# A change to a kernel

A Trainium2 kernel in raw Bass. Each change is traced through the code before it is run; then its result is given, and at the end why.

## The inputs

From the reference program:

~~~python
kernel_name = 'mk_adaln_d2_jaxref_r8_abd6d9'
~~~

The reference program's inputs, by name, type and shape:

~~~text
L0_attn_x: float32 [1, 1024, 256]
L0_attn_Wq: float32 [2048, 256]
L0_attn_Wk: float32 [512, 256]
L0_attn_Wv: float32 [512, 256]
L0_attn_Wo: float32 [256, 2048]
L0_attn_q_scale: float32 [128]
L0_attn_k_scale: float32 [128]
L0_ffn_w_gate: float32 [256, 64]
L0_ffn_w_shared_up: float32 [256, 128]
L0_ffn_w_shared_down: float32 [64, 256]
L0_ffn_w_up: float32 [64, 256, 64]
L0_ffn_w_down: float32 [64, 32, 256]
L0_c: float32 [1, 256]
L0_wmod: float32 [256, 1536]
L1_attn_log_A_diag: float32 [128]
L1_attn_B_mat: float32 [128, 256]
L1_attn_C_mat: float32 [256, 128]
L1_attn_D_vec: float32 [256]
L1_attn_ln_w: float32 [256]
L1_attn_ln_b: float32 [256]
L1_ffn_gate_weight: float32 [8, 256]
L1_ffn_gate_up_proj: float32 [8, 1024, 256]
L1_ffn_down_proj: float32 [8, 256, 512]
L1_c: float32 [1, 256]
L1_wmod: float32 [256, 1536]
~~~

## The kernel

This version passes the check below. Parts that the changes do not touch are left out, as marked.

~~~python
import concourse.bass as bass
from concourse import mybir
from contextlib import ExitStack
F32 = mybir.dt.float32
F32R = mybir.dt.float32r
BF16 = mybir.dt.bfloat16
I32 = mybir.dt.int32
U32 = mybir.dt.uint32
ALU = mybir.AluOpType
ACT = mybir.ActivationFunctionType
AX = mybir.AxisListType
P = 128
T, D = 1024, 256
NT = T // P
KC = D // P
NG, HPG, HD = 4, 4, 128
# ... lines 17 to 22 left out
QKV = HPG * HD + 2 * HD
# ... lines 24 to 29 left out
MASKED = -1e30
EPS_Q = 1e-6
EPS_LN = 1e-5
RSQRT_SEED = float(0x5F3759DF)
NEWTON = 3
# ... lines 35 to 37 left out
PHASE = 4 * HPG
PVLAG = 6
# ... lines 40 to 42 left out
FIRST = -12
# ... lines 44 to 48 left out
SPREAD = 136
UNITS = 2 * (1 + IT0)
# ... lines 51 to 56 stand in the diff
NUNITS = 3
ROTATING = (4, 5, 7)
# ... lines 59 to 77 left out
                out.append((k, u, 4 * u, min(4, blocks(k) - 4 * u)))
    return out
# ... lines 80 to 86 stand in the diff
                out.append(("kv", 4 * half + t))
            if s == every * t + 1:
                out.append(("q", 4 * half + t))
            if s == every * t + 3:
                out.append(("qt", 4 * half + t))
        if s == (11 if every == 1 else 14):
            out.append(("kt", half))
# ... lines 94 to 100 stand in the diff
    return None
def bank_plan():
    order, at, groups, needed, first_unit, whole_head = [], {}, 0, {}, {}, {}
    for n in range(FIRST, LAST):
        row = at.setdefault(n, [])
        def take(kind, index, detail=None):
# ... lines 107 to 116 left out
        for kind, index in projection_at(n):
# ... lines 118 to 125 left out
        for half in range(2):
# ... lines 127 to 146 left out
def program(nc, x_d, w_attn_d, w_out_d, qk_scale_d, gate0_d, ffn0_d, c_d, wmod_d, const_d,
            ssm_vec_d, bmat_d, cmat_d, lnwb_d, gate1_d, gate_up_d, down1_d, out_d, wt0_d, rows1_d, pairs1_d):
    ctx = ExitStack()
    def sem(name):
        return ctx.enter_context(nc.semaphore(name))
    def keep(name, shape, dt=F32):
        return ctx.enter_context(nc.sbuf_tensor(name, shape, dt))
    with ctx:
        x = keep("x", [P, NT, D])
        ident = keep("ident", [P, P])
# ... lines 157 to 163 left out
        modc = keep("modc", [P, 2, 8])
        opc = keep("opc", [P, 2, 8])
        csb = keep("csb", [P, 4, P])
        gates = keep("gates", [P, 4, D])
        one = keep("one", [P, 1])
        ccol = keep("ccol", [P, 4])
        cth = keep("cth", [P, 4])
        csil = keep("csil", [P, 4])
        qks = keep("qks", [P, 2])
        stat = keep("stat", [P, NT, 6])
        mv = keep("mv", [P, NT, 2])
        shift = keep("shift", [P, NT])
        rs_in = keep("rs_in", [P, NT * 5])
        rs_y = keep("rs_y", [P, NT * 5])
        rs_t = keep("rs_t", [P, NT * 5])
        def stage(*specs):
            with ExitStack() as s:
                return [s.enter_context(nc.sbuf_tensor(name, shape, dt)) for name, shape, dt in specs]
        (hT_hi, hT_lo) = stage(("hT_hi", [P, KC, T], F32R), ("hT_lo", [P, KC, T], F32R))
# ... lines 183 to 187 left out
        def weights(name, shape, dt=F32):
            return first_layer.enter_context(nc.sbuf_tensor(name, shape, dt))
        wqkv_hi = weights("wqkv_hi", [P, KC, QKV], F32R)
        (wqkv_raw,) = stage(("wqkv_raw", [P, KC, QKV], F32))
        (wqkv_lo,) = stage(("wqkv_lo", [P, KC, QKV], F32R))
        weights("under_wqkv", [P, KC, QKV])
        q_f = weights("q_f", [P, 2, HPG * HD])
        k_f = weights("k_f", [P, 4, HD])
        sq = weights("sq", [P, HPG * HD])
        sqk = weights("sqk", [P, HD])
        hT_a, xn_a, wmod, const, gmag, gsgn, grow = stage(
            ("hT_a", [P, KC, T], F32), ("xn_a", [P, NT, D], F32),
            ("wmod", [P, KC, 6 * D], F32), ("const", [P, 4 * P + 1], F32),
            ("gmag", [P, 2, D], F32), ("gsgn", [P, 2, D], F32), ("grow", [P, 2, D], F32))
        qT_hi, qT_lo = [], []
        for c in range(2):
            qT_hi.append(weights(f"qT_hi{c}", [P, HPG, 512], F32R))
            qT_lo.append(weights(f"qT_lo{c}", [P, HPG, 512], F32R))
        kT_hi = weights("kT_hi", [P, 3, 512], F32R)
        kT_lo = weights("kT_lo", [P, 3, 512], F32R)
        wo_hi = weights("wo_hi", [P, HPG, D], F32R)
        (wo_raw,) = stage(("wo_raw", [P, HPG, D], F32))
        (wo_lo,) = stage(("wo_lo", [P, HPG, D], F32R))
        weights("under_wo", [P, HPG, D])
        (v_hi, v_lo, prob, pT_hi, pT_lo, oT_hi, oT_lo, r_sb, o_f, mx, negb, rsum, rinv, rqs, gabs) = stage(
            ("v_hi", [P, 16, HD], F32R), ("v_lo", [P, 16, HD], F32R),
            ("prob", [P, 3, T], F32),
            ("pT_hi", [P, NUNITS, 4, 512], F32R), ("pT_lo", [P, NUNITS, 4, 512], F32R),
            ("oT_hi", [P, HPG, 512], F32R), ("oT_lo", [P, HPG, 512], F32R),
            ("r_sb", [P, 2, 512], F32), ("o_f", [P, 512], F32),
            ("mx", [P, 2], F32), ("negb", [P, 2], F32), ("rsum", [P, 2, 4], F32), ("rinv", [P, 2, 4], F32),
            ("rqs", [P, NT, HPG], F32), ("gabs", [P, 2, D], F32))
        (_, wmod1_t) = stage(("under_wmod1", [P, 28 * 256], F32), ("wmod1_t", [P, KC, 6 * D], F32))
        first_layer.close()
        HT = NT // 2
        xn_h = keep("xn_h", [P, HT, D])
        hT_h = keep("hT_h", [P, KC, 512])
        key = keep("key", [P, HT, E0])
# ... lines 226 to 237 left out
        w_sp, wbc, _, th, fa, fb, fc, hid_hi, hid_lo = stage(
# ... lines 239 to 267 left out
        x_b = keep("x_b", [P, NT, D])
        wmod1 = [wmod1_t[:, kc, :] for kc in range(KC)]
# ... lines 270 to 272 left out
        ps = ctx.enter_context(nc.psum_tensor("ps", [P, 8, 512], F32))
# ... lines 274 to 294 left out
        wbc_in = [sem(f"wbc_in{b}") for b in range(NC0)]
        w_high = sem("w_high")
        xg_in = [sem(f"xg_in{b}") for b in range(NXG)]
        yo_out = [sem(f"yo_out{b}") for b in range(NYO)]
        y_in = [sem(f"y_in{b}") for b in range(4)]
        (w1_loaded, rows_stored, chosen_ready, counted1, map_ready, mapped, slots_ready, owners_ready, xg_transposed,
         xgT_ready, gate_done, value_done, tanh1_done, fa1_done, hid1_done, hid_transposed, hidT_ready, expert_done,
         y_ready, y_summed) = [sem(n) for n in (
# ... lines 303 to 305 left out
        w_scaled = sem("w_scaled")
        one_ready = sem("one_ready")
        first_mod_loaded = sem("first_mod_loaded")
        rest_mod_loaded = sem("rest_mod_loaded")
        mod1_loaded = sem("mod1_loaded")
# ... lines 311 to 316 stand in the diff
        key_copied = sem("key_copied")
        x_kept = sem("x_kept")
        gates1_ready = sem("gates1_ready")
        x_shifted = sem("x_shifted")
        x_out = sem("x_out")
        def weighted_by(k):
            return 2 + k if k < IT0 else 3 + k
        def tiles_of(h):
            return range(4 * h, 4 * h + 4)
# ... lines 326 to 336 stand in the diff
            for g in range(NG):
                if g < NG - 1:
                    sp.wait_ge(projected, g * NT + NT)
                    sp.dma_start(wqkv_raw[:], w_attn_d[g + 1]).then_inc(wqkv_raw_in, 16)
                if g > 0:
                    sp.wait_ge(wo_done, g * 4)
                    sp.dma_start(wo_raw[:], w_out_d[g]).then_inc(wo_raw_in, 16)
            def load_weights(u):
                if u >= NW:
                    sp.wait_ge(down_done, u - NW + 1)
                sp.dma_start(w_raw[:, u % NW, 1, :], ffn0_d[u % (1 + IT0)]).then_inc(w_raw_in[u % NW], 16)
# ... lines 348 to 401 left out
        def _(pool):
            nc.gpsimd.memset(one[:], 1.0).then_inc(one_ready, 1)
            pool.wait_ge(one_ready, 1)
            def split(raw, hi, lo, raw_in, value, high, high_value, ready):
# ... lines 406 to 410 left out
                nc.gpsimd.tensor_tensor(lo, raw, hi, ALU.subtract).then_inc(ready, 1)
            def outputs_low(m):
                pool.wait_ge(oT_hi_done, m + 1)
                nc.gpsimd.tensor_tensor(oT_lo[:, m % HPG, :], o_f[:], oT_hi[:, m % HPG, :],
                                        ALU.subtract).then_inc(oT_lo_done, 1)
            def normalise_keys(half):
                pool.wait_ge(keys_copied, 4 * half + 4)
                pool.wait_ge(qk_norm_step, half * NORM_STEPS + NORM_STEPS - 1)
# ... lines 419 to 424 stand in the diff
                pool.wait_ge(wo_scaled, g + 1)
                split(wo_raw[:], wo_hi[:], wo_lo[:], wo_raw_in, 16 * g + 16, wo_high, g + 1, wo_ready)
# ... lines 427 to 431 left out
            def weights_low(u):
                b = u % NW
                pool.wait_ge(w_high, u + 1)
                nc.gpsimd.tensor_tensor(w_sp[:, b, 1, :], w_raw[:, b, 1, :], w_sp[:, b, 0, :],
                                        ALU.subtract).then_inc(w_ready, 1)
            def shifted_rows(h):
                pool.wait_ge(gates1_ready, 2)
                pool.wait_ge(x_kept, 2 * h + 2)
# ... lines 440 to 447 stand in the diff
                    if m >= 0:
                        outputs_low(m)
                normalise_keys(2 * g + 1)
                outputs_low(2 * HPG * g)
# ... lines 452 to 481 left out
            for b in range(NB1 + ahead):
# ... lines 483 to 489 left out
                if b >= ahead:
                    d = b - ahead
                    pool.wait_ge(y_ready, d + 1)
                    nc.gpsimd.indirect_dma_start(
                        out=pairs1_d, out_offset=bass.IndirectOffsetOnAxis(ap=pair_i[:, d:d + 1], axis=0),
                        in_=yo[:, d % NYO, :], in_offset=None, bounds_check=TOPK1 * T - 1, oob_is_err=False
# ... lines 496 to 504 stand in the diff
            nc.scalar.activation(before_b[:], const[:, 2 * P:3 * P], ACT.Copy)
# ... lines 506 to 523 stand in the diff
                                     bias=modc[:, layer, col + kc:col + kc + 1],
                                     scale=opc[:, layer, col + 2 + kc:col + 3 + kc]).then_inc(h_full, 1)
            def input_high(h, kc):
                act.wait_ge(h_full, 4 + 2 * h + kc + 1)
                nc.scalar.activation(hT_hi[:, kc, 512 * h:512 * h + 512], hT_h[:, kc, :], ACT.Copy).then_inc(h_hi, 1)
            rows1 = rows1_d.rearrange("(t p) d -> p t d", p=P)
            def store_rows(h, act_count):
                act.wait_ge(rows_normed, act_count)
                if h == 1:
                    act.wait_ge(ln_normed, NT + 4)
                act.dma_start(rows1[:, 4 * h:4 * h + 4, :], xn_r[:, 4 * h:4 * h + 4, :]).then_inc(rows_stored, 16)
            def normalise_rows(shifts, tiles, last=False):
# ... lines 536 to 542 stand in the diff
                                     scale=-1.0).then_inc(logits_exp, 1)
            def combine_out(h, bank):
# ... lines 545 to 547 left out
                nc.scalar.activation(wT[:], ps[0:E0, bank, :], ACT.Copy).then_inc(wT_ready, 1)
                act.wait_ge(wT_ready, h + 1)
                act.dma_start(wt0_d[:, 512 * h:512 * h + 512], wT[:]).then_inc(wT_stored, 16)
            def rows_into_sums(h):
                act.wait_ge(banks_marked, h + 1)
                for r in range(2):
                    nc.scalar.activation(ps[:, SUMS[h] + r, :],
                                         x[:, 4 * h + 2 * r:4 * h + 2 * r + 2, :].rearrange("p r d -> p (r d)"),
                                         ACT.Copy).then_inc(x_in_sum, 1)
            def keep_rows(h):
                act.wait_ge(sums_read, h + 1)
                for r in range(2):
                    nc.scalar.activation(x[:, 4 * h + 2 * r:4 * h + 2 * r + 2, :].rearrange("p r d -> p (r d)"),
                                         ps[:, SUMS[h] + r, :], ACT.Copy).then_inc(x_kept, 1)
            def weights_high(u):
                b = u % NW
                act.wait_ge(w_scaled, u + 1)
# ... lines 565 to 571 stand in the diff
                unit = UNIT_BASE[m] + u
                act.wait_ge(p_transposed, index + 1)
                if unit >= NUNITS:
                    act.wait_ge(pv_done, UNIT_FREE[unit - NUNITS])
                nc.scalar.activation(pT_hi[:, unit % NUNITS, 0:nb, qi * P:(qi + 1) * P],
                                     ps[:, ROTATING[place % 3], 0:nb * P].rearrange("p (j t) -> p j t", j=nb),
                                     ACT.Copy).then_inc(pT_hi_done, 1)
            def softmax_step(n):
# ... lines 580 to 585 left out
                nc.scalar.activation(prob[:, n % 3, 0:w],
                                     ps[:, pair:pair + 2, :].rearrange("p b k -> p (b k)")[:, 0:w], ACT.Exp,
                                     bias=negb[:, n % 2:n % 2 + 1], scale=rqs[:, 4 * c + qi, h:h + 1],
                                     accum_out=rsum[:, m % 2, qi:qi + 1]).then_inc(exp_done, 1)
            def keys_values(j, bank):
                act.wait_ge(kv_projected, j + 1)
                nc.scalar.activation(sqk[:], ps[:, bank, 0:HD], ACT.Square,
                                     accum_out=rs_in[:, 16 + j % 4:17 + j % 4]).then_inc(key_sums, 1)
                nc.scalar.activation(v_hi[:, j % 16, :], ps[:, bank, HD:2 * HD], ACT.Copy).then_inc(v_split, 1)
                act.wait_ge(key_sums, j + 1)
            def queries(j, bank):
# ... lines 597 to 600 left out
                if j >= 2:
                    act.wait_ge(q_transposed, j - 1)
# ... lines 603 to 608 stand in the diff
                                     ACT.Copy, scale=qks[:, 0:1]).then_inc(qT_hi_done, 1)
            def keys_high(half, bank):
                act.wait_ge(k_transposed, half + 1)
                nc.scalar.activation(kT_hi[:, half % 3, :], ps[:, bank, :], ACT.Copy,
                                     scale=qks[:, 1:2]).then_inc(kT_hi_done, 1)
            def spread_sums(m, bank):
# ... lines 615 to 617 left out
                nc.scalar.activation(r_sb[:, m % 2, :], ps[:, bank, :], ACT.Copy).then_inc(r_copied, 1)
            for n in range(FIRST, LAST):
# ... lines 620 to 624 left out
                for kind, index, detail, place in BANK_AT[n]:
# ... lines 626 to 636 left out
                    elif kind == "rows":
                        modulate(0, 0, 4, index, bank)
                        input_high(0, index)
                    elif kind == "route":
# ... lines 641 to 646 stand in the diff
                    normalise_rows(1, (0, 1))
                if n == 126:
                    normalise_rows(1, (2, 3))
                m = head_at(n, OLAG)
                if m is not None:
                    act.wait_ge(o_normed, m + 1)
                    if m >= HPG and m % HPG == 0:
                        act.wait_ge(wo_done, 2 * (m // HPG))
                    nc.scalar.activation(oT_hi[:, m % HPG, :], o_f[:], ACT.Copy).then_inc(oT_hi_done, 1)
            def half_tanh(u):
# ... lines 657 to 659 left out
                nc.scalar.activation(th[:, u % 2, :], ps[:, UPS[u % 2], :], ACT.Tanh, scale=0.5).then_inc(tanh_done, 1)
# ... lines 661 to 717 left out
            def tokens_in(b):
# ... lines 719 to 721 left out
                for kc in range(KC):
                    nc.scalar.activation(xgT[:, b % 2, kc, :], ps[:, 0, kc * P:(kc + 1) * P], ACT.Identity,
                                         bias=modc[:, 1, 4 + kc:5 + kc],
                                         scale=opc[:, 1, 6 + kc:7 + kc]).then_inc(xgT_ready, 1)
# ... lines 726 to 732 left out
            for b in range(NB1 + 1):
                if b < NB1:
# ... lines 735 to 737 left out
                    nc.scalar.activation(th1[:, b % 2, :], ps[:, 4 + b % 2, :], ACT.Tanh,
                                         scale=0.5).then_inc(tanh1_done, 1)
# ... lines 740 to 744 left out
        def _(dve):
            steps = [0]
            def link(ins):
                steps[0] += 1
                ins.then_inc(vec_step, 1)
                dve.wait_ge(vec_step, steps[0])
            def root_seed(s, link_):
                link_(nc.vector.tensor_scalar(rs_y[:, s].bitcast(I32), rs_in[:, s].bitcast(I32), -0.5, RSQRT_SEED,
                                              ALU.mult, ALU.add))
            def root_step(s, link_):
                v, y, t = rs_in[:, s], rs_y[:, s], rs_t[:, s]
                link_(nc.vector.tensor_tensor(t, y, y, ALU.mult))
                link_(nc.vector.scalar_tensor_tensor(t, t, -0.5, v, ALU.mult, ALU.mult))
                link_(nc.vector.scalar_tensor_tensor(y, t, 1.5, y, ALU.add, ALU.mult))
            def of(tiles):
                return slice(tiles[0], tiles[-1] + 1)
            def stats(src, tiles, ready=lambda t: None):
                for t in tiles:
                    ready(t)
                    ins = nc.vector.bn_stats(stat[:, t, :], src(t))
                return ins
            def variances(tiles):
                for t in tiles:
# ... lines 768 to 785 stand in the diff
                link(nc.vector.tensor_scalar(sign, sign, -1.0, None, ALU.add))
                link(nc.vector.scalar_tensor_tensor(size, rows, -1.0, rows, ALU.mult, ALU.max))
                link(nc.vector.scalar_tensor_tensor(gates[:, 2 * layer:2 * layer + 2, :], size, 0.25, sign,
                                                    ALU.max, ALU.mult))
            def input_low(count, src, kc, s):
                dve.wait_ge(h_hi, count)
# ... lines 792 to 821 stand in the diff
                ins.then_inc(qk_norm_step, 1)
                dve.wait_ge(qk_norm_step, norm_steps[0])
            def norm_part(half, part):
                v, y, t = rs_in[:, 0:20], rs_y[:, 0:20], rs_t[:, 0:20]
                if part == 0:
                    dve.wait_ge(key_sums, 4 * half + 4)
                    dve.wait_ge(square_sums, 4 * half + 4)
# ... lines 829 to 852 left out
            def probs_low(index, detail, place):
# ... lines 854 to 857 left out
                dst = (slice(None), unit % NUNITS, slice(0, nb), slice(qi * P, (qi + 1) * P))
                nc.vector.tensor_tensor(pT_lo[dst],
                                        ps[:, ROTATING[place % 3], 0:nb * P].rearrange("p (j t) -> p j t", j=nb),
                                        pT_hi[dst], ALU.subtract).then_inc(pT_lo_done, 1)
            def keys_values(j, bank):
# ... lines 863 to 865 left out
                nc.vector.tensor_copy(k_f[:, j % 4, :], ps[:, bank, 0:HD]).then_inc(keys_copied, 1)
                nc.vector.tensor_tensor(v_lo[:, j % 16, :], ps[:, bank, HD:2 * HD], v_hi[:, j % 16, :],
                                        ALU.subtract).then_inc(kv_copied, 1)
            def query_sums(j):
                dve.wait_ge(squares, j + 1)
                nc.vector.reduce_sum(rs_in[:, HPG * (j % 4):HPG * (j % 4) + HPG],
# ... lines 872 to 877 stand in the diff
                    qks[:, 0:1], qT_hi[c][:, :, t * P:(t + 1) * P], ALU.mult, ALU.subtract).then_inc(qT_lo_done, 1)
            def keys_low(half, bank):
                dve.wait_ge(kT_hi_done, half + 1)
                nc.vector.scalar_tensor_tensor(kT_lo[:, half % 3, :], ps[:, bank, :], qks[:, 1:2],
                                               kT_hi[:, half % 3, :], ALU.mult, ALU.subtract).then_inc(kT_lo_done, 1)
            def add_output(y, bank):
                dve.wait_ge(wo_done, y + 1)
                t0 = 2 * (y % 4)
                nc.vector.tensor_tensor(x[:, t0:t0 + 2, :], x[:, t0:t0 + 2, :],
                                        ps[:, bank, :].rearrange("p (r d) -> p r d", r=2), ALU.add).then_inc(y_added, 1)
# ... lines 888 to 924 left out
            for n in range(FIRST, LAST):
# ... lines 926 to 960 left out
                        capped_weights(0, bank)
# ... lines 962 to 980 stand in the diff
                if n == 122:
                    variances(tiles_of(0))
                if n == 123:
                    root_steps(tiles_of(0), 2)
# ... lines 985 to 1026 left out
            def scan(h):
                dve.wait_ge(a_step, 2)
                dve.wait_ge(u_done, h + 1)
                nc.vector.tensor_tensor_scan(hs[:, h * 512:h * 512 + 512], a_disc[:].to_broadcast([P, 512]),
                                             ps[:, SUMS[h], :], 0.0 if h == 0 else hs[:, 511:512], ALU.mult,
                                             ALU.add).then_inc(scanned, 1)
                dve.wait_ge(scanned, h + 1)
            def state_rows(h):
                for mc in range(KC):
                    dve.wait_ge(hc_done, 2 * h + mc + 1)
                    nc.vector.scalar_tensor_tensor(zT[:, mc, :], hT_h[:, mc, :], opd[:, mc:mc + 1],
                                                   ps[:, SUMS[h] + 1 - mc, :], ALU.mult, ALU.add).then_inc(z_ready, 1)
            def state_stats(h):
                link(stats(sums_of(h), tiles_of(h), lambda t: dve.wait_ge(z_transposed, 2 * h + (t % 4) // 2 + 1)))
            def state_weighted(h):
                for t in tiles_of(h):
                    ins = nc.vector.scalar_tensor_tensor(xn_h[:, t % 4, :], sums_of(h)(t), mv[:, t, 0:1], lnwb[:, 0, :],
                                                         ALU.subtract, ALU.mult)
                link(ins)
# ... lines 1046 to 1052 stand in the diff
                gate(u)
                if u == 0:
                    dve.wait_ge(y_added, 4 * NG)
                    link(stats(xt, tiles_of(1)))
                    variances(tiles_of(1))
# ... lines 1058 to 1212 left out
            for hf in range(2):
                for k in range(TOPK1):
                    dve.wait_ge(y_in[2 * hf + k], 16)
                    if k:
                        dve.wait_ge(y_summed, hf + 1)
                    for t in range(4 * hf, 4 * hf + 4):
                        ins = nc.vector.scalar_tensor_tensor(x[:, t, :], y_pair[k][:, t, :], wpair[:, k, t:t + 1],
                                                             x[:, t, :], ALU.mult, ALU.add)
                    ins.then_inc(x_out if k else y_summed, 1)
        @block.tensor
        def _(pe):
            def three(out, w_hi_, w_lo_, m_hi, m_lo, start, stop):
# ... lines 1225 to 1238 stand in the diff
                                              ident[:])
                ins.then_inc(ln_transposed, 1)
            def mod_columns(w, layer, bank, col, kinds):
                for i, kind in enumerate(kinds):
                    for mc in range(KC):
                        j = col + KC * i + mc
                        for kc in range(KC):
                            ins = nc.tensor.matmul(ps[:, bank, j:j + 1],
                                                   w[kc][:, kind * D + mc * P:kind * D + (mc + 1) * P],
                                                   csil[:, 2 * layer + kc:2 * layer + kc + 1],
                                                   start=(kc == 0), stop=(kc == KC - 1), skip_group_check=True)
                return ins
            def gate_rows(w, layer, bank):
                for i, kind in enumerate((2, 5)):
                    for kc in range(KC):
                        ins = nc.tensor.matmul(ps[:, bank, i * D:(i + 1) * D], csb[:, 2 * layer + kc, :],
                                               w[kc][:, kind * D:(kind + 1) * D],
                                               start=(kc == 0), stop=(kc == KC - 1), skip_group_check=True)
                return ins
            wmod0 = [wmod[:, kc, :] for kc in range(KC)]
            pe.wait_ge(c_ready, 1)
# ... lines 1260 to 1271 stand in the diff
                kind, index = BANK_ORDER[place - 3]
                if kind == "p":
# ... lines 1274 to 1284 left out
                elif kind == "rows":
                    pe.wait_ge(h_full, 4 + index + 1)
# ... lines 1287 to 1372 left out
            def up(u):
# ... lines 1374 to 1378 left out
                for v in range(2):
                    for kc in range(KC):
                        cols = slice((2 * kc + v) * P, (2 * kc + v + 1) * P)
# ... lines 1382 to 1384 left out
            def down(u):
# ... lines 1386 to 1389 left out
                for t in range(4):
                    tok = slice(t * P, (t + 1) * P)
                    ins = three(ps[:, SUMS[h] + t // 2, (t % 2) * D:(t % 2 + 1) * D], hid_hi[:, u % 2, tok],
                                hid_lo[:, u % 2, tok], w_sp[:, b, 0, 4 * P:], w_sp[:, b, 1, 4 * P:], False, False)
                ins.then_inc(down_done, 1)
# ... lines 1395 to 1406 stand in the diff
                    up(0)
                if 0 <= n < STEPS:
# ... lines 1409 to 1416 left out
                for kind, index, detail, place in BANK_AT[n]:
                    bank = ROTATING[place % 3]
# ... lines 1419 to 1428 stand in the diff
                        pe.wait_ge(q_copied, index + 1)
                        for h in range(HPG):
                            ins = nc.tensor.transpose(ps[:, bank, h * P:(h + 1) * P],
                                                      q_f[:, index % 2, h * HD:(h + 1) * HD], ident[:])
# ... lines 1433 to 1606 left out
def kernel(L0_attn_x, L0_attn_Wq, L0_attn_Wk, L0_attn_Wv, L0_attn_Wo, L0_attn_q_scale, L0_attn_k_scale,
# ... lines 1608 to 1618 left out
    for g in range(NG):
        rows = slice(g * HPG * HD, (g + 1) * HPG * HD)
        kv = slice(g * HD, (g + 1) * HD)
        cols = np.concatenate([a(L0_attn_Wq)[rows].T, a(L0_attn_Wk)[kv].T, a(L0_attn_Wv)[kv].T], axis=1)
# ... lines 1623 to 1638 left out
    const = np.concatenate([np.eye(P), np.where(n[None, :] > n[:, None], MASKED, 0.0), n[:, None] < n[None, :],
                            np.broadcast_to(n, (P, P)), n[:, None]], axis=1).astype(np.float32)
    ins = {
        "x": a(L0_attn_x).reshape(T, D),
        "w_attn": np.stack(w_attn), "w_out": np.stack(w_out),
        "qk_scale": np.stack([a(L0_attn_q_scale), a(L0_attn_k_scale)], axis=1),
        "gate0": k_on_partitions(a(L0_ffn_w_gate)), "ffn0": np.stack(ffn0),
        "c": np.concatenate([a(L0_c).reshape(KC, P).T, a(L1_c).reshape(KC, P).T], axis=1),
# ... lines 1647 to 1654 left out
    ins = {k: np.ascontiguousarray(v) for k, v in ins.items()}
# ... lines 1656 to 1664 left out
~~~

## The check

Each version is built for the chip and then run in the instruction-level simulator with its race detector on. The run must end, and the outputs must be finite and agree with the reference within bounds. A version can fail by a data race, a semaphore race, a deadlock, NaN or inf, wrong values, a read of memory that it has not written, or a refusal by the build. The simulator fills memory that was never written with NaN and refuses most reads of bytes that still belong to an earlier tile. The race detector takes semaphore waits and drains, with what follows from them, as order. Queue order serves between TensorE's matmuls and transposes, except in the row-tile case below; on another engine it does not order a compute instruction's write after an earlier compute instruction's read, whatever the distance. It also counts as data races, when nothing orders them, two engines on one PSUM bank and 32-partition quadrant, reads included; two matmuls from different row tiles of one tiling mode into one bank and quadrant; and two Pool instructions in which different Q7 cores both read or both write the same 16 partitions, the cores being counted from each operand's start partition. A wait on an engine's compute instruction covers its earlier compute instructions. Most reads of SBUF or PSUM bytes last written under another tensor's name are refused, padding included.

## Change 1, to the kernel above

~~~diff
--- before.py
+++ after.py
@@ -51,6 +51,9 @@
 NW = 7
 NC0 = 4
 SUMS = (0, 6)
+LNC = 20
+REST_LATE = 3
+INPUT_BANKS = ((1, 3), (3, 6))
 UPS = (2, 4)
 PIECES = [[[0], [1], [2, 3]], [[0, 1, 2, 3], [4, 5], [6, 7]]]
 NP = 3
@@ -80,7 +83,7 @@
 def projection_at(n):
     out = []
     for half in range(PHASES):
-        s = n - (FIRST if half == 0 else PHASE * (half - 1))
+        s = n - (FIRST if half == 0 else PHASE * (half - 1) + (REST_LATE if half == 1 else 0))
         every = 1 if half % 2 or half == 0 else 2
         for t in range(4):
             if s == every * t:
@@ -94,7 +97,7 @@
     return out
 def norm_part_at(n):
     for half in range(PHASES):
-        s = n - (FIRST if half == 0 else PHASE * (half - 1))
+        s = n - (FIRST if half == 0 else PHASE * (half - 1) + (REST_LATE if half == 1 else 0))
         part = s - (5 if half % 2 or half == 0 else 8)
         if 0 <= part < 5:
             return half, part
@@ -311,6 +314,12 @@
         mod_copied = sem("mod_copied")
         banks_marked = sem("banks_marked")
         x_in_sum = sem("x_in_sum")
+        c_loaded = sem("c_loaded")
+        scales_loaded = sem("scales_loaded")
+        x_rest_loaded = sem("x_rest_loaded")
+        gates0_ready = sem("gates0_ready")
+        cols_done = sem("cols_done")
+        cols_copied = sem("cols_copied")
         sums_read = sem("sums_read")
         shift_ready = sem("shift_ready")
         rows_normed = sem("rows_normed")
@@ -326,11 +335,11 @@
         block = ctx.enter_context(nc.Block())
         @block.sync
         def _(sp):
-            sp.dma_start(ccol[:], c_d).then_inc(setup_loaded, 16)
+            sp.dma_start(ccol[:], c_d).then_inc(c_loaded, 16)
+            sp.dma_start(wmod[:, :, 0:2 * D], wmod_d[:, 0, :, 0:2 * D]).then_inc(first_mod_loaded, 16)
             sp.dma_start(const[:], const_d).then_inc(setup_loaded, 16)
-            sp.dma_start(wmod[:, :, 0:2 * D], wmod_d[:, 0, :, 0:2 * D]).then_inc(first_mod_loaded, 16)
-            sp.dma_start(qks[:], qk_scale_d).then_inc(setup_loaded, 16)
             sp.dma_start(wqkv_raw[:], w_attn_d[0]).then_inc(wqkv_raw_in, 16)
+            sp.dma_start(qks[:], qk_scale_d).then_inc(scales_loaded, 16)
             sp.dma_start(wmod[:, :, 2 * D:], wmod_d[:, 0, :, 2 * D:]).then_inc(rest_mod_loaded, 16)
             sp.dma_start(wo_raw[:], w_out_d[0]).then_inc(wo_raw_in, 16)
             sp.dma_start(wmod1_t[:], wmod_d[:, 1, :, :]).then_inc(mod1_loaded, 16)
@@ -419,6 +428,7 @@
                 nc.gpsimd.tensor_tensor(k_f[:], k_f[:], rs_y[:, 16:20].unsqueeze(2).to_broadcast([P, 4, HD]),
                                         ALU.mult).then_inc(k_normed, 1)
             def output_weights(g):
+                pool.wait_ge(gates0_ready, 1)
                 pool.wait_ge(wo_raw_in, 16 * g + 16)
                 nc.gpsimd.tensor_tensor(wo_raw[:], wo_raw[:], gates[:, 0:1, :].to_broadcast([P, HPG, D]),
                                         ALU.mult).then_inc(wo_scaled, 1)
@@ -440,8 +450,9 @@
                 nc.gpsimd.tensor_tensor(x_b[:, 4 * h:4 * h + 4, :], x[:, 4 * h:4 * h + 4, :],
                                         lnwb[:, 1:2, :].to_broadcast([P, HT, D]), ALU.add).then_inc(x_shifted, 1)
             pool.wait_ge(wqkv_high, 1)
-            pool.wait_ge(ln_normed, NT)
-            nc.gpsimd.tensor_tensor(wqkv_lo[:], wqkv_raw[:], wqkv_hi[:], ALU.subtract).then_inc(wqkv_ready, 1)
+            for cols in (slice(HPG * HD, QKV), slice(0, HPG * HD)):
+                nc.gpsimd.tensor_tensor(wqkv_lo[:, :, cols], wqkv_raw[:, :, cols], wqkv_hi[:, :, cols],
+                                        ALU.subtract).then_inc(wqkv_ready, 1)
             normalise_keys(0)
             for g in range(NG):
                 for m in range(2 * HPG * g - 2, 2 * HPG * g):
@@ -496,9 +507,12 @@
                     ).then_inc(yo_out[d % NYO], 16)
         @block.scalar
         def _(act):
-            act.dma_start(x[:], x_d.rearrange("(t p) d -> p t d", p=P)).then_inc(x_loaded, 16)
-            act.wait_ge(setup_loaded, 48)
+            x_rows = x_d.rearrange("(t p) d -> p t d", p=P)
+            act.dma_start(x[:, 0:4, :], x_rows[:, 0:4, :]).then_inc(x_loaded, 16)
+            act.dma_start(x[:, 4:8, :], x_rows[:, 4:8, :]).then_inc(x_rest_loaded, 16)
+            act.wait_ge(c_loaded, 16)
             nc.scalar.activation(cth[:], ccol[:], ACT.Tanh, scale=0.5).then_inc(c_tanh, 1)
+            act.wait_ge(setup_loaded, 16)
             nc.scalar.activation(ident[:], const[:, 0:P], ACT.Copy)
             nc.scalar.activation(ident_b[:], const[:, 0:P], ACT.Copy)
             nc.scalar.activation(mask_b[:], const[:, P:2 * P], ACT.Copy)
@@ -506,18 +520,15 @@
             nc.scalar.activation(iota128[:], const[:, 3 * P:3 * P + NB1], ACT.Copy, scale=float(SLOTS1))
             nc.scalar.activation(row_id[:], const[:, 4 * P:4 * P + 1], ACT.Copy)
             nc.scalar.activation(iota[:], const[:, 3 * P:4 * P], ACT.Copy).then_inc(consts_ready, 1)
-            def modulate_input():
+            def modulate_input(hf, kc):
                 act.wait_ge(mod_ready, 1)
-                for hf in range(2):
-                    for kc in range(KC):
-                        b = 2 * hf + kc
-                        act.wait_ge(ln_transposed, b + 1)
-                        cols = hT_a[:, kc, hf * 512:hf * 512 + 512]
-                        nc.scalar.activation(cols, ps[:, 4 + b, :], ACT.Identity, bias=modc[:, 0, kc:kc + 1],
-                                             scale=opc[:, 0, 2 + kc:3 + kc]).then_inc(h_full, 1)
-                        act.wait_ge(h_full, b + 1)
-                        nc.scalar.activation(hT_hi[:, kc, hf * 512:hf * 512 + 512], cols,
-                                             ACT.Copy).then_inc(h_hi, 1)
+                b = 2 * hf + kc
+                act.wait_ge(ln_transposed, b + 1)
+                cols = hT_a[:, kc, hf * 512:hf * 512 + 512]
+                nc.scalar.activation(cols, ps[:, INPUT_BANKS[hf][kc], :], ACT.Identity, bias=modc[:, 0, kc:kc + 1],
+                                     scale=opc[:, 0, 2 + kc:3 + kc]).then_inc(h_full, 1)
+                act.wait_ge(h_full, b + 1)
+                nc.scalar.activation(hT_hi[:, kc, hf * 512:hf * 512 + 512], cols, ACT.Copy).then_inc(h_hi, 1)
             def modulate(k, layer, col, kc, bank):
                 act.wait_ge(ln_transposed, 4 + 2 * k + kc + 1)
                 nc.scalar.activation(hT_h[:, kc, :], ps[:, bank, :], ACT.Identity,
@@ -536,7 +547,7 @@
                 act.wait_ge(shift_ready, shifts)
                 for t in tiles:
                     nc.scalar.activation(xn_r[:, t, :] if last else xn_h[:, t % 4, :], x[:, t, :], ACT.Identity, bias=shift[:, t:t + 1],
-                                         scale=rs_y[:, t:t + 1]).then_inc(rows_normed, 1)
+                                         scale=rs_y[:, LNC + t:LNC + t + 1]).then_inc(rows_normed, 1)
             def inverse_sigmoids(h, bank):
                 act.wait_ge(logits_done, h + 1)
                 nc.scalar.activation(sig[:], ps[:, bank, 0:HT * E0].rearrange("p (t e) -> p t e", t=HT), ACT.Exp,
@@ -565,7 +576,8 @@
                 nc.scalar.activation(w_sp[:, b, 0, :], w_raw[:, b, 1, :], ACT.Copy).then_inc(w_high, 1)
             act.wait_ge(wqkv_raw_in, 16)
             nc.scalar.activation(wqkv_hi[:], wqkv_raw[:], ACT.Copy).then_inc(wqkv_high, 1)
-            modulate_input()
+            for kc in range(KC):
+                modulate_input(0, kc)
             def probs_high(index, detail, place):
                 k, u, j0, nb = detail
                 m, g, c, h, qi = step_of(k)
@@ -603,6 +615,8 @@
                 nc.scalar.activation(q_f[:, j % 2, :], ps[:, bank, :], ACT.Copy).then_inc(q_copied, 1)
             def queries_high(j, bank):
                 act.wait_ge(q_transposed, j + 1)
+                if j == 0:
+                    act.wait_ge(scales_loaded, 16)
                 c, t = divmod(j % NT, 4)
                 nc.scalar.activation(qT_hi[c][:, :, t * P:(t + 1) * P],
                                      ps[:, bank, :].rearrange("p (h t) -> p h t", h=HPG),
@@ -641,6 +655,8 @@
                         inverse_sigmoids(0, bank)
                     elif kind == "spread":
                         combine_out(0, bank)
+                if n in (1, 2):
+                    modulate_input(1, n - 1)
                 if 121 <= n < 124:
                     weights_high(n - 121)
                 if n == 125:
@@ -768,18 +784,20 @@
                     ins = nc.vector.bn_aggr(mv[:, t, :], stat[:, t, :])
                 link(ins)
                 s = of(tiles)
-                link(nc.vector.tensor_scalar(rs_in[:, s], mv[:, s, 1], EPS_LN, None, ALU.add))
-                root_seed(s, link)
+                link(nc.vector.tensor_scalar(rs_in[:, roots_of(tiles)], mv[:, s, 1], EPS_LN, None, ALU.add))
+                root_seed(roots_of(tiles), link)
+            def roots_of(tiles):
+                return slice(LNC + tiles[0], LNC + tiles[-1] + 1)
             def root_steps(tiles, k):
                 for _ in range(k):
-                    root_step(of(tiles), link)
+                    root_step(roots_of(tiles), link)
             def shifts(tiles):
                 s = of(tiles)
-                nc.vector.scalar_tensor_tensor(shift[:, s], mv[:, s, 0], -1.0, rs_y[:, s], ALU.mult,
+                nc.vector.scalar_tensor_tensor(shift[:, s], mv[:, s, 0], -1.0, rs_y[:, roots_of(tiles)], ALU.mult,
                                                ALU.mult).then_inc(shift_ready, 1)
             def normalise(src, dst, tiles):
                 for t in tiles:
-                    nc.vector.tensor_scalar(dst[:, t % dst.shape[1], :], src(t), mv[:, t, 0:1], rs_y[:, t:t + 1],
+                    nc.vector.tensor_scalar(dst[:, t % dst.shape[1], :], src(t), mv[:, t, 0:1], rs_y[:, LNC + t:LNC + t + 1],
                                             ALU.subtract, ALU.mult).then_inc(ln_normed, 1)
             def signed_gates(rows, sign, size, layer):
                 link(nc.vector.tensor_scalar(sign, rows, 0.0, 2.0, ALU.is_ge, ALU.mult))
@@ -792,30 +810,25 @@
                 nc.vector.tensor_tensor(hT_lo[:, kc, s], src, hT_hi[:, kc, s], ALU.subtract).then_inc(h_lo, 1)
             def prelude_low(h, kc):
                 input_low(4 + 2 * h + kc + 1, hT_h[:, kc, :], kc, slice(512 * h, 512 * h + 512))
-            dve.wait_ge(setup_loaded, 48)
             nc.vector.memset(ones_b[:], 1.0)
+            dve.wait_ge(c_loaded, 16)
             dve.wait_ge(c_tanh, 1)
             link(nc.vector.scalar_tensor_tensor(csil[:], cth[:], 1.0, ccol[:], ALU.add, ALU.mult))
             link(nc.vector.tensor_scalar(csil[:], csil[:], 0.5, None, ALU.mult))
             nc.vector.tensor_copy(csb[:], csil[:].unsqueeze(2).to_broadcast([P, 4, P])).then_inc(c_ready, 1)
+            def input_lows(hf):
+                for kc in range(KC):
+                    s = slice(hf * 512, hf * 512 + 512)
+                    input_low(2 * hf + kc + 1, hT_a[:, kc, s], kc, s)
             dve.wait_ge(x_loaded, 16)
-            link(stats(lambda t: x[:, t, :], range(NT)))
-            variances(range(NT))
-            root_steps(range(NT), NEWTON)
-            normalise(lambda t: x[:, t, :], xn_a, range(NT))
+            link(stats(lambda t: x[:, t, :], tiles_of(0)))
+            variances(tiles_of(0))
+            root_steps(tiles_of(0), NEWTON)
+            normalise(lambda t: x[:, t, :], xn_a, tiles_of(0))
             dve.wait_ge(mod_done, 1)
             nc.vector.tensor_copy(modc[:, 0, 0:4], ps[:, 0, 0:4])
             nc.vector.tensor_scalar(opc[:, 0, 0:4], ps[:, 0, 0:4], 1.0, None, ALU.add).then_inc(mod_ready, 1)
-            for hf in range(2):
-                for kc in range(KC):
-                    s = slice(hf * 512, hf * 512 + 512)
-                    input_low(2 * hf + kc + 1, hT_a[:, kc, s], kc, s)
-            dve.wait_ge(mod_done, 2)
-            nc.vector.tensor_copy(modc[:, 0, 4:8], ps[:, 2, 0:4])
-            nc.vector.tensor_scalar(opc[:, 0, 4:8], ps[:, 2, 0:4], 1.0, None, ALU.add)
-            nc.vector.tensor_copy(grow[:], ps[:, 1, :].rearrange("p (r d) -> p r d", r=2)).then_inc(mod_copied, 1)
-            dve.wait_ge(mod_copied, 1)
-            signed_gates(grow[:], gsgn[:], gmag[:], 0)
+            input_lows(0)
             norm_steps = [0]
             def norm_link(ins):
                 norm_steps[0] += 1
@@ -872,6 +885,8 @@
                                      sq[:].rearrange("p (h d) -> p h d", d=HD), AX.X).then_inc(square_sums, 1)
             def queries_low(j, bank):
                 dve.wait_ge(qT_hi_done, j + 1)
+                if j == 0:
+                    dve.wait_ge(scales_loaded, 16)
                 c, t = divmod(j % NT, 4)
                 nc.vector.scalar_tensor_tensor(
                     qT_lo[c][:, :, t * P:(t + 1) * P], ps[:, bank, :].rearrange("p (h t) -> p h t", h=HPG),
@@ -962,19 +977,36 @@
                 chain = norm_part_at(n)
                 if chain is not None:
                     norm_part(*chain)
+                if n == -2:
+                    dve.wait_ge(x_rest_loaded, 16)
+                    link(stats(lambda t: x[:, t, :], tiles_of(1)))
+                    variances(tiles_of(1))
+                if n == -1:
+                    root_steps(tiles_of(1), NEWTON)
+                    normalise(lambda t: x[:, t, :], xn_a, tiles_of(1))
+                if n == 0:
+                    dve.wait_ge(cols_done, 1)
+                    nc.vector.tensor_copy(modc[:, 0, 4:8], ps[:, 2, 0:4])
+                    nc.vector.tensor_scalar(opc[:, 0, 4:8], ps[:, 2, 0:4], 1.0, None, ALU.add).then_inc(cols_copied, 1)
+                if n == 2:
+                    input_lows(1)
                 rows = ps[:, 1, :].rearrange("p (r d) -> p r d", r=2)
-                if n == 1:
-                    dve.wait_ge(mod_done, 3)
+                for i in range(2):
+                    g = gates[:, 2 * i:2 * i + 2, :]
+                    first = (4, 10)[i]
+                    if n == first:
+                        dve.wait_ge(mod_done, 2 + i)
+                        link(nc.vector.tensor_scalar(g, rows, 0.0, 2.0, ALU.is_ge, ALU.mult))
+                    if n == first + 1:
+                        link(nc.vector.tensor_scalar(g, g, -1.0, None, ALU.add))
+                        link(nc.vector.tensor_tensor(gabs[:], rows, g, ALU.mult))
+                    if n == first + 2:
+                        nc.vector.scalar_tensor_tensor(g, gabs[:], 0.25, g, ALU.max,
+                                                       ALU.mult).then_inc((gates0_ready, gates1_ready)[i], 1)
+                if n == 9:
+                    dve.wait_ge(cols_done, 2)
                     nc.vector.tensor_copy(modc[:, 1, :], ps[:, 3, 0:8])
-                    nc.vector.tensor_scalar(opc[:, 1, :], ps[:, 3, 0:8], 1.0, None, ALU.add)
-                    link(nc.vector.tensor_scalar(gates[:, 2:4, :], rows, 0.0, 2.0, ALU.is_ge, ALU.mult))
-                if n == 3:
-                    link(nc.vector.tensor_scalar(gates[:, 2:4, :], gates[:, 2:4, :], -1.0, None, ALU.add))
-                    nc.vector.tensor_tensor(gabs[:], rows, gates[:, 2:4, :], ALU.mult).then_inc(mod_copied, 1)
-                if n == 5:
-                    dve.wait_ge(mod_copied, 2)
-                    nc.vector.scalar_tensor_tensor(gates[:, 2:4, :], gabs[:], 0.25, gates[:, 2:4, :], ALU.max,
-                                                   ALU.mult).then_inc(gates1_ready, 1)
+                    nc.vector.tensor_scalar(opc[:, 1, :], ps[:, 3, 0:8], 1.0, None, ALU.add).then_inc(cols_copied, 1)
                 if n == 121:
                     dve.wait_ge(y_added, 4 * NG - 2)
                     link(stats(lambda t: x[:, t, :], tiles_of(0)))
@@ -1046,7 +1078,7 @@
             def state_added(h):
                 dve.wait_ge(x_shifted, h + 1)
                 for t in tiles_of(h):
-                    ins = nc.vector.scalar_tensor_tensor(x[:, t, :], xn_h[:, t % 4, :], rs_y[:, t:t + 1], x_b[:, t, :],
+                    ins = nc.vector.scalar_tensor_tensor(x[:, t, :], xn_h[:, t % 4, :], rs_y[:, LNC + t:LNC + t + 1], x_b[:, t, :],
                                                          ALU.mult, ALU.add)
                 link(ins)
             for u in range(UNITS):
@@ -1225,14 +1257,13 @@
                 nc.tensor.matmul(out, w_hi_, m_hi, start=start, stop=False, skip_group_check=True)
                 nc.tensor.matmul(out, w_hi_, m_lo, start=False, stop=False, skip_group_check=True)
                 return nc.tensor.matmul(out, w_lo_, m_hi, start=False, stop=stop, skip_group_check=True)
-            def transpose_input():
-                for hf in range(2):
-                    pe.wait_ge(ln_normed, 4 * hf + 4)
-                    for kc in range(KC):
-                        for t in range(4):
-                            ins = nc.tensor.transpose(ps[:, 4 + 2 * hf + kc, t * P:(t + 1) * P],
-                                                      xn_a[:, 4 * hf + t, kc * P:(kc + 1) * P], ident[:])
-                        ins.then_inc(ln_transposed, 1)
+            def transpose_input(hf):
+                pe.wait_ge(ln_normed, 4 * hf + 4)
+                for kc in range(KC):
+                    for t in range(4):
+                        ins = nc.tensor.transpose(ps[:, INPUT_BANKS[hf][kc], t * P:(t + 1) * P],
+                                                  xn_a[:, 4 * hf + t, kc * P:(kc + 1) * P], ident[:])
+                    ins.then_inc(ln_transposed, 1)
             def transpose_rows(rows, t0, kc, bank):
                 for t in range(HT):
                     ins = nc.tensor.transpose(ps[:, bank, t * P:(t + 1) * P], rows[:, t0 + t, kc * P:(kc + 1) * P],
@@ -1260,12 +1291,8 @@
             pe.wait_ge(first_mod_loaded, 16)
             mod_columns(wmod0, 0, 0, 0, (0, 1)).then_inc(mod_done, 1)
             pe.wait_ge(consts_ready, 1)
-            transpose_input()
-            pe.wait_ge(rest_mod_loaded, 16)
-            mod_columns(wmod0, 0, 2, 0, (3, 4))
-            gate_rows(wmod0, 0, 1).then_inc(mod_done, 1)
-            pe.wait_ge(h_lo, 4)
-            pe.wait_ge(mod_copied, 1)
+            transpose_input(0)
+            pe.wait_ge(h_lo, 2)
             def bank_free(place):
                 if place < 3:
                     return
@@ -1395,12 +1422,23 @@
             pe.wait_ge(wqkv_ready, 1)
             for n in range(FIRST, LAST):
                 if n == -1:
+                    pe.wait_ge(rest_mod_loaded, 16)
+                    mod_columns(wmod0, 0, 2, 0, (3, 4)).then_inc(cols_done, 1)
+                    gate_rows(wmod0, 0, 1).then_inc(mod_done, 1)
+                if n == 1:
+                    transpose_input(1)
+                    pe.wait_ge(cols_copied, 1)
+                if n == PVLAG:
+                    pe.wait_ge(h_full, 4)
+                if n == 8:
                     pe.wait_ge(mod1_loaded, 16)
+                    pe.wait_ge(gates0_ready, 1)
                     mod_columns(wmod1, 1, 3, 0, (0, 1))
-                    mod_columns(wmod1, 1, 3, 4, (3, 4))
+                    mod_columns(wmod1, 1, 3, 4, (3, 4)).then_inc(cols_done, 1)
                     gate_rows(wmod1, 1, 1).then_inc(mod_done, 1)
                 if n == PHASE:
-                    pe.wait_ge(mod_copied, 2)
+                    pe.wait_ge(gates1_ready, 1)
+                    pe.wait_ge(cols_copied, 2)
                 if n == FIRST_UP:
                     pe.wait_ge(h_lo, 6)
                     pe.wait_ge(exp_done, STEPS)
@@ -1419,10 +1457,14 @@
                     if kind == "kv":
                         bank_free(place)
                         if index % NT == 0:
-                            pe.wait_ge(wqkv_ready, index // NT + 1)
+                            pe.wait_ge(wqkv_ready, index // NT + (2 if index else 1))
+                        if index == 4:
+                            pe.wait_ge(h_lo, 4)
                         project(ps[:, bank, 0:2 * HD], index % NT, slice(HPG * HD, QKV)).then_inc(kv_projected, 1)
                     elif kind == "q":
                         bank_free(place)
+                        if index == 0:
+                            pe.wait_ge(wqkv_ready, 2)
                         project(ps[:, bank, :], index % NT, slice(0, HPG * HD)).then_inc(projected, 1)
                     elif kind == "qt":
                         bank_free(place)
~~~

### Trace

1. Hunks in order.
- Constants LNC=20, REST_LATE=3, INPUT_BANKS=((1,3),(3,6)). Half 1 of the projections and its norm chain start 3 steps later.
- New semaphores c_loaded, scales_loaded, x_rest_loaded, gates0_ready, cols_done, cols_copied.
- SP: loads reordered, with separate semaphores for ccol and qks.
- Pool: `output_weights` waits on gates0_ready. `wqkv_lo` is made in two column pieces.
- ACT: x loads in halves. `modulate_input(hf, kc)` runs for half 0 in the prologue and for half 1 at n=1,2.
- DVE: layer norm roots use columns 20..27. Half 1 statistics run at n=-2, normalise at n=-1, lows at n=2. Gates of layer 0 at n=4..6, of layer 1 at n=10..12. Columns copied at n=0 and 9.
- PE: half 0 transposed before the loop, half 1 at n=1. Layer 0 rest columns at n=-1. Layer 1 columns and gates move from n=-1 to n=8. Waits on wqkv_ready are renumbered.

2. LNC columns: rs_in, rs_y and rs_t are NT*5 = 40 wide. The query/key norm uses 0:20 and layer norm uses 20..27. Is a reader left on the old columns? The `rows_normed` activation, `normalise`, `shifts` and `state_added` all moved to LNC+t. This closes in the printed lines.

3. wqkv pieces: wqkv_raw and wqkv_lo come from two `stage` calls that both start at the same place, so lo is written over raw. The first piece covers columns 512:768 and the second 0:512. Neither overwrites raw bytes the other still needs. wqkv_ready reaches 2 for group 0, so group g is ready at g+2. The code has `index // NT + (2 if index else 1)`: index 0 gives 1, index 8 gives 3. "q" index 0 waits for 2. The counts agree. The removed `ln_normed` wait on Pool leaves its wait on wqkv_high, which covers raw and hi.

4. x, ccol and qks: DVE waits x_loaded for tiles 0..3, and x_rest_loaded at n=-2 for tiles 4..7. ACT and DVE each wait scales_loaded at j=0. ACT waits c_loaded before `cth`. All close.

5. PSUM: half 0 is transposed into banks 1 and 3, half 1 into 3 and 6. PE waits h_lo 2 before the loop, and DVE reaches that after both ACT reads of banks 1 and 3. At n=PVLAG PE waits h_full 4, which protects bank 6. Bank 2 holds the columns from n=-1 and PE waits cols_copied 1 at n=1. Gate rows of layer 1 overwrite bank 1 after gates0_ready. The printed waits close these; where the score banks are chosen is left out.

6. SBUF overlays of the first stage. `stage` frees on exit, and `weights` then takes the same bytes. In KiB from the base: hT_a 0..8, xn_a 8..16, wmod 16..28. Over them lie qT_hi0 0..8, qT_lo0 8..16, qT_hi1 16..24 and qT_lo1 24..32. Before the change PE waited h_lo 4 ahead of the loop, so every use of hT_a and xn_a was over before the queries were written. Is that still so? Half 0 has "qt" at s=3..6, that is n=-9..-6, filling qT_hi0 and qT_lo0. Afterwards, at n=-1, DVE writes xn_a tiles 4..7, at 12..16 KiB, which are heads 2 and 3 of qT_lo0. At n=1 ACT writes hT_a[:, 0, 512:1024], at 2..4 KiB, which is head 1 of qT_hi0. At n=2 it writes 6..8 KiB, head 3. The scores of head 1 begin at step 4 and read qT_hi0 bytes last written under the name hT_a. This suspicion does not close: it is a refused read, around n=4.

7. Are those overwrites races as well? ACT's write at n=1 follows ln_transposed, which follows ln_normed 8, which follows DVE's earlier reads of qT_hi0. So the write is ordered after the old contents. Whether the later PE read is ordered behind it hangs on score waits left out here.

8. Second overlay. In the stage after under_wo, v_hi is 8 KiB, v_lo 8, prob 3*1024*4 = 12, so pT_hi starts at 28 KiB, with 8 KiB per unit. The other stage has under_wmod1 of 28*256*4 = 28 KiB, so wmod1_t takes 28..40 KiB: unit 0 of pT_hi and half of unit 1. Its writer is the SP load that increments mod1_loaded. Its only printed wait was at n=-1 on PE, before any probability was transposed, and that ordered both the load and the reads ahead of pT_hi.

9. Now `pe.wait_ge(mod1_loaded, 16)` stands at n=8. What orders ACT's first write to pT_hi[:, 0, 0:1, 0:128], 512 bytes at 28 KiB? `probs_high` waits p_transposed 1, and the pv_done wait is skipped for unit < NUNITS. p_transposed comes from PE at an early step: head 0 is multiplied with the values at about PVLAG = 6, so its probabilities are written before that. The exact lag is left out, but it comes before n=8. The PE waits up to there are rest_mod_loaded, cols_copied, h_full and the data chain. None follows from mod1_loaded.

10. Can another load's semaphore stand in? wqkv_raw_in and wo_raw_in belong to loads issued before wmod1_t. The Trainium skill's DMA page says two DMAs through the same engine are not ordered and that only the full completion count tells that data has landed. So SP queue order gives nothing here. The DMA write of wmod1_t and ACT's write of pT_hi unit 0 touch the same bytes with nothing between them.

11. At n=8 PE would in addition read wmod1_t bytes already replaced by pT_hi, a second refused read. The remaining new pieces, gabs at n=5 and 11 and the moved gates, lie past 40 KiB of that stage or in their own tensors, with links between steps.

12. Ranking: the unordered DMA and ACT writes on pT_hi unit 0 arise with the first stored probabilities, a few steps into the loop. The refused read of qT_hi0 head 1 arises at step 4, and that of wmod1_t at n=8. Failure looks near certain. The first is expected to be the race between the wmod1_t load and pT_hi, with the refused read of overlaid bytes as the close alternative.

Verdict before the run: it fails with a data race (chance of passing: 4 in 100).

### Result

The version failed with a data race.

~~~text
RaceCondition: Single-core race (core 0)
WRITE(pT_hi) without proper synchronization with prior op WRITE(wmod1_t) that updates mod1_loaded to 16, but this WRITE only waited on mod1_loaded >= 0. The prior op is SDMA packets on HWDGE queue of SP (qSPDynamicHW) engines 0,1,2,3,4,5,6,7,8,9,10,11,12,13,14,15 (#7 on engine 0).
Prior Instruction I-59 :  SP DMACopy out=[dt.float32@wmod1_t_set:[[3072, 128], [1, 3072]]] in=[dt.float32@in_wmod_set+3072:[[6144, 128], [1, 3072]]] queue=qSPDynamicHW mode=Copy oob_is_err=True cce_op=AluOpType.bypass single_packet=False ant_dge_precooked=True  update:S[mod1_loaded]+=16
Current Instruction I-807 : ACT Activation wait:S[p_transposed]>=1 out=[dt.float32r@pT_hi_set:[[6144, 128], [1, 128]]] in=[dt.float32@ps_set+2560:[[4096, 128], [1, 128]], 0, 1, 0] func=ActivationFunctionType.Copy  update:S[pT_hi_done]++1
~~~

## Why change 1 failed

Another version passed the same check. Against the failing version:

~~~diff
--- before.py
+++ after.py
@@ -198,10 +198,7 @@
         k_f = weights("k_f", [P, 4, HD])
         sq = weights("sq", [P, HPG * HD])
         sqk = weights("sqk", [P, HD])
-        hT_a, xn_a, wmod, const, gmag, gsgn, grow = stage(
-            ("hT_a", [P, KC, T], F32), ("xn_a", [P, NT, D], F32),
-            ("wmod", [P, KC, 6 * D], F32), ("const", [P, 4 * P + 1], F32),
-            ("gmag", [P, 2, D], F32), ("gsgn", [P, 2, D], F32), ("grow", [P, 2, D], F32))
+        (const,) = stage(("const", [P, 4 * P + 1], F32))
         qT_hi, qT_lo = [], []
         for c in range(2):
             qT_hi.append(weights(f"qT_hi{c}", [P, HPG, 512], F32R))
@@ -220,7 +217,10 @@
             ("r_sb", [P, 2, 512], F32), ("o_f", [P, 512], F32),
             ("mx", [P, 2], F32), ("negb", [P, 2], F32), ("rsum", [P, 2, 4], F32), ("rinv", [P, 2, 4], F32),
             ("rqs", [P, NT, HPG], F32), ("gabs", [P, 2, D], F32))
-        (_, wmod1_t) = stage(("under_wmod1", [P, 28 * 256], F32), ("wmod1_t", [P, KC, 6 * D], F32))
+        _, wmod, _, hT_a, _, xn_a, wmod1_t = stage(
+            ("beside_v", [P, 16 * 256], F32), ("wmod", [P, KC, 6 * D], F32), ("beside_pT", [P, 16 * 256], F32),
+            ("hT_a", [P, KC, T], F32), ("beside_pT_lo", [P, 16 * 256], F32), ("xn_a", [P, NT, D], F32),
+            ("wmod1_t", [P, KC, 6 * D], F32))
         first_layer.close()
         HT = NT // 2
         xn_h = keep("xn_h", [P, HT, D])
~~~

The reported pair is the SP load I-59 into `wmod1_t` and the ACT write I-807 into `pT_hi`. The failing overlay puts 28*256*4 bytes = 28 KiB below `wmod1_t`. `v_hi`, `v_lo` and `prob` take 8+8+12 = 28 KiB, so `pT_hi` starts on the same byte.

Before the change PE met `pe.wait_ge(mod1_loaded, 16)` at n == -1, ahead of every probability transpose, so `p_transposed` carried that order to ACT. The change moves the wait to n == 8. I-807 waits only for `p_transposed` >= 1, raised earlier, so nothing it waits on implies the load has landed.

Hunk 2 puts `wmod1_t` at 16+12+16+8+16+8 = 76 KiB, exactly after `pT_hi` (28..52) and `pT_lo` (52..76), under `oT_hi` and 4 KiB of `oT_lo`. The first `oT_hi` write waits for `o_normed`, which likely follows PE's n == 8 block; those lags are left out. This cures the overlap and keeps the late wait.

The deciding rule comes from the message and the Trainium skill's DMA page: a DMA's full completion count, not a partial one, shows that its data has landed, and here I-807 had only waited on `mod1_loaded` >= 0. A chip would be harmed too (not run): a late load can overwrite probabilities, and at n == 8 PE would read weights that `pT_hi` had already replaced.

The trace in hindsight. Steps 8 to 10 decided it: the shared 28 KiB address, the moved wait, and no other order. The message confirms the first write, 128 elements at `pT_hi` offset 0 under `p_transposed` >= 1, which settles step 9's doubt. That step guessed the left-out lag.

Step 10 is false in "belong to loads issued before wmod1_t": the group loop issues `w_attn_d[g + 1]` and `w_out_d[g]` later on the same semaphores. Only their first 16 come from earlier loads, and those first counts tell nothing of `wmod1_t`.

The refused reads of steps 6 and 11 were not run; step 6 rests on left-out score steps, step 11 on the same lag. The passing version has neither overlay: hunk 1 leaves only `const` under the query tensors, and hunk 2 moves `hT_a`, `xn_a` and `wmod1_t` away.

To carry over. When a wait on a load is moved later in a kernel whose buffers share bytes, add up the offsets of the loaded buffer and list the writers of every tensor over it; each must still be ordered behind the load and behind its last reader.
